# Deformable convolution block followed by attention and a top-two expert layer

A Trainium2 kernel in raw Bass, and a series of changes to it. Each change is traced through the code, then its result is given.

The convolution stage normalises eight images, computes per-tap offsets and masks, and samples values by matrix products with hat functions `a` (rows) and `b` (columns). For image i, TensorE runs nine `sample` batches into a ring of three `ps_t` tiles, VectorE's `weight` multiplies each half batch by `a_rep` into the `prod` ring, and TensorE's `reduce` sums those products in `ps_d`. Between batches TensorE runs `job` steps through the one bank `ps_m`: offsets, values and replicated rows of image i + 1, and the output of image i - 1. ScalarE copies out of PSUM and applies the hats, GpSimd forms low parts, tables and masked hats, and the sync queue fans `a` out to `a_rep`. Counting semaphores order everything, and a token stage then applies attention and the experts to `t_tok`.

## The inputs

The reference program's inputs, by name, type and shape:

~~~text
x: float32 [8, 16, 16, 64]
L0_conv_dw_w: float32 [3, 3, 1, 64]
L0_conv_dw_b: float32 [64]
L0_conv_om_w: float32 [64, 216]
L0_conv_om_b: float32 [216]
L0_conv_vp_w: float32 [64, 64]
L0_conv_vp_b: float32 [64]
L0_conv_op_w: float32 [64, 64]
L1_attn_Wq: float32 [64, 64]
L1_attn_bq: float32 [64]
L1_attn_Wk: float32 [64, 64]
L1_attn_bk: float32 [64]
L1_attn_Wv: float32 [64, 64]
L1_attn_bv: float32 [64]
L1_ffn_gate_w: float32 [64, 16]
L1_ffn_gate_b: float32 [16]
L1_ffn_w1: float32 [16, 64, 128]
L1_ffn_w2: float32 [16, 64, 128]
L1_ffn_w3: float32 [16, 128, 64]
~~~

## The kernel

This version passes the check below. Parts that the changes do not touch are left out, as marked.

~~~python
from contextlib import ExitStack
import concourse.bass as bass
from concourse import mybir
F32 = mybir.dt.float32
F32R = mybir.dt.float32r
BF16 = mybir.dt.bfloat16
ALU = mybir.AluOpType
ACT = mybir.ActivationFunctionType
AX_X = mybir.AxisListType.X
P = 128
IMAGES, H, W, C = 8, 16, 16, 64
PIX = H * W
TT = IMAGES * PIX // P
TPI = PIX // P
GROUPS = 8
GC = C // GROUPS
TAPS = 9
OFFSETS = 2 * TAPS
OMJ = 3 * TAPS
DUO = 2
DUOS = GROUPS // DUO
QUADS = 4
SLABS = IMAGES // 2
SELS = 9
ROWS = 120
BANK = 512
PAIRS = (TAPS + 1) // 2
BATCHES = TAPS
WPI = 2 * BATCHES
TRING, PROD, LAG = 3, 6, 2
EXPERTS, HIDDEN = 16, 128
SCALE = float(C) ** -0.5
GN_EPS, LN_EPS = 1e-5, 1e-5
def positive(value):
    return not isinstance(value, int) or value > 0
def count(eng, value):
    return value if isinstance(value, int) else eng.snap(value)
def spread(ap, dim, n):
    ap = ap.unsqueeze(dim)
    return ap.broadcast_to([n if k == dim else size for k, size in enumerate(ap.shape)])
KEEP = {"pair": P, "fold": 2 * 32, "rows": DUO, "vp_w": 2 * C, "vp_bias": DUO * GC, "op_w": C, "dw": TAPS,
        "dw_bias": 1, "om_b": QUADS, "kernel_at": QUADS}
START = {"om_w": QUADS * P, "sel": SELS * P, "grid": QUADS * PIX}
KEEP_COLS, START_COLS = sum(KEEP.values()), sum(START.values())
def columns(pack):
    ends, end = [], 0
    for width in pack.values():
        ends.append(slice(end, end + width))
        end += width
    return ends
def conv_stage(nc, d, t_tok, pack, pack_in):
    with ExitStack() as ctx:
        def sb(name, shape, dt=F32, where=ctx):
            return where.enter_context(nc.sbuf_tensor(name, shape, dt))
        def sem(name):
            return ctx.enter_context(nc.semaphore(name))
        keep = sb("keep", [P, KEEP_COLS])
        at = dict(zip(KEEP, columns(KEEP)))
        pair = keep[:, at["pair"]]
        fold = keep[:, at["fold"]].rearrange("p (h c) -> p h c", h=2)
        rows = keep[:, at["rows"]]
        vp_w = keep[:, at["vp_w"]].rearrange("p (h c) -> p h c", h=2)
        vp_bias = keep[:, at["vp_bias"]]
        op_w = keep[:, at["op_w"]]
        dw = keep[:, at["dw"]]
        dw_bias = keep[:, at["dw_bias"]]
        om_b = keep[:, at["om_b"]]
        kernel_at = keep[:, at["kernel_at"]]
        start = sb("start", [P, START_COLS])
        ahead = dict(zip(START, columns(START)))
        om_w = start[:, ahead["om_w"]].rearrange("p (q c) -> p q c", q=QUADS)
# ... lines 72 to 99 left out
        ps_t = [ctx.enter_context(nc.psum_tensor(f"ps_t{i}", [P, 2, BANK], F32)) for i in range(TRING)]
        ps_d = ctx.enter_context(nc.psum_tensor("ps_d", [P, BANK], F32))
        ps_m = ctx.enter_context(nc.psum_tensor("ps_m", [P, BANK], F32))
# ... lines 103 to 132 left out
        reduced = sem("reduced")
        d_copied = sem("d_copied")
        out_ps = sem("out_ps")
        t_done = sem("t_done")
        xview = d["x"].rearrange("n h w c -> (n h w) c").rearrange("(t p) c -> p t c", p=P)
        inner = lambda s: xpad[:, s, 1:H + 1, 1:W + 1]
        Y, X, M = 0, 1, 2
        REPS = [(Y, 0), (M, 0), (Y, 1), (M, 1), (X, 0), (Y, 2), (M, 2), (Y, 3), (M, 3), (Y, 4), (M, 4),
                (X, 1), (X, 2), (X, 3)]
        JOBS = [("om", 0), ("om", 1), ("v", 0)] + [("rep", r) for r in range(len(REPS))]
        JOBS.insert(2 * LAG + 1, ("out", 0))
        RESIDUAL_AT = 2 * LAG + 1
        TAPS_AT = (4, 5, 7, 8, 10, 11, 13, 14, 16)
        XV_AT = 6
        def pair_taps(k):
            return slice(2 * k, min(2 * k + 2, TAPS))
        def product(w, par):
            return prod[(WPI * par + w) % PROD]
        block = ctx.enter_context(nc.Block())
        @block.sync
        def _(sp):
            sp.dma_start(x_turned[:, :, :, :].rearrange("p s y x -> p (s y x)"), d["x_turned"]).then_inc(x_in, 16)
            sp.dma_start(keep[:, :], d["keep"]).then_inc(keep_in, 16)
            sp.dma_start(start[:, :], d["start"]).then_inc(start_in, 16)
            sp.dma_start(t_tok[:, :, :], xview).then_inc(tokens_in, 16)
            sp.dma_start(pack[:, :], d["attention"]).then_inc(pack_in, 16)
            def fill(n, par):
                used = count(sp, WPI * (n - 1))
                if positive(used):
                    sp.wait_ge(weighted, used)
                for k in range(PAIRS):
                    sp.wait_ge(a_done, PAIRS * n + k + 1)
                    for m in range(DUOS):
                        src = a[32 * m:32 * m + 32, pair_taps(k), :]
                        sp.dma_start(a_rep[par][:, m, pair_taps(k), :],
                                     src.unsqueeze(1).broadcast_to([32, 4, src.shape[1], PIX]))\
                          .then_inc(a_filled[k], 16)
            fill(0, 0)
            fill(1, 1)
            with sp.Fori(1, IMAGES // 2) as it:
                for par in range(2):
                    fill(2 * it + par, par)
        @block.tensor
        def _(pe):
            pe.wait_ge(keep_in, 16)
            pe.wait_ge(chan_stats, SLABS)
            pe.matmul(ps_m[:, 0:SLABS], pair, chan[:, :, 0], start=True, stop=True).then_inc(pair_sums, 1)
            pe.wait_ge(gn_steps, 4)
            pe.matmul(ps_m[:, SLABS:2 * SLABS], pair, gvar[:, :], start=True, stop=True).then_inc(pair_sums, 1)
            def offsets(half, n, slab, par):
                h = 64 * par
                if half == 0:
                    pe.wait_ge(taps_done, TAPS * (slab + 1))
                    if positive(n):
                        pe.wait_ge(rep_out, len(REPS) * n)
                else:
                    pe.wait_ge(om_copied, 2 * n + 1)
                for q in range(2):
                    mm = pe.matmul(ps_m[:, q * PIX:(q + 1) * PIX], om_w[h:h + 64, 2 * half + q, :],
                                   conv[h:h + 64, :, :].rearrange("p y x -> p (y x)"), start=True, stop=True)
                mm.then_inc(om_ps, 1)
            def values(n, slab, par):
                pe.wait_ge(om_copied, 2 * n + 2)
                pe.wait_ge(xv_ready, slab + 1)
                for y in range(H):
                    for m in range(DUOS):
                        mm = pe.matmul(ps_m[32 * m:32 * m + 32, 16 * y:16 * y + 16],
                                       xv[:, y, :, :].rearrange("p r x -> p (r x)"),
                                       vp_w[:, par, 16 * m:16 * m + 16],
                                       start=True, stop=True)
                mm.then_inc(v_ps, 1)
            def output(i, free_sem, free):
                pe.wait_ge(d_copied, i + 1)
                pe.wait_ge(free_sem, free)
                for t in range(TPI):
                    for h in range(2):
                        mm = pe.matmul(ps_m[:, t * C:(t + 1) * C],
                                       d_sb[:, h * PIX + t * P:h * PIX + (t + 1) * P], op_w,
                                       start=h == 0, stop=h == 1)
                mm.then_inc(out_ps, 1)
            def replicate(r, n, free_sem, free):
                kind, k = REPS[r]
                pe.wait_ge(free_sem, free)
                if r in (0, 5):
                    pe.wait_ge(om_low, 2 * n + (1 if r == 0 else 2))
                if k < PAIRS - 1:
                    parts = [(k, 2 * kind), (k, 2 * kind + 1)]
                else:
                    parts = [(0, 6), (1, 7)] if kind == Y else [(2, 8)]
                for s, (q, which) in enumerate(parts):
                    mm = pe.matmul(ps_m[:, s * PIX:(s + 1) * PIX], sel[:, which, :], om_r[:, q, :],
                                   start=True, stop=True)
                mm.then_inc(rep_ps, 1)
            def sample(v, i, par):
                if v == 0:
                    pe.wait_ge(vt_ready, i + 1)
                if v in (0, 2, 4, 6, 8):
                    pe.wait_ge(b_done, PAIRS * i + (1, 3, 4, 5, 2)[v // 2])
                if positive(WPI * i + 2 * v - 1):
                    pe.wait_ge(weighted, WPI * i + 2 * v - 1)
                for m in range(DUOS):
                    r = slice(32 * m, 32 * m + 32)
                    out = ps_t[(2 * v + m // 2) % TRING][:, m % 2, :]
                    if v < BATCHES - 1:
                        mm = pe.matmul(out, vt[par][r, v % 2, :, :, :].rearrange("p j y c -> p (j y c)"),
                                       b[par][r, pair_taps(v // 2), :].rearrange("p t x -> p (t x)"),
                                       start=True, stop=True)
                    else:
                        for h in range(2):
                            mm = pe.matmul(out[:, h * PIX:(h + 1) * PIX], vt[par][r, h, :, :, :].rearrange("p j y c -> p (j y c)"),
                                           b[par][r, TAPS - 1, :], start=True, stop=True)
                    if m % 2:
                        mm.then_inc(sampled, 1)
            def reduce(v, i, par):
                pe.wait_ge(weighted, WPI * i + 2 * v + 2)
                if v == 0:
                    if positive(i):
                        pe.wait_ge(d_copied, i)
                for m in range(DUOS):
                    r = slice(32 * m, 32 * m + 32)
                    p = product(2 * v + m // 2, par)[:, m % 2, :]
                    if v < BATCHES - 1:
                        mm = pe.matmul(ps_d[r, :], fold[:, v % 2, :], p, start=v == 0, stop=False,
                                       skip_group_check=True)
                    else:
                        for h in range(2):
                            mm = pe.matmul(ps_d[r, h * PIX:(h + 1) * PIX], fold[:, h, :],
                                           p[:, h * PIX:(h + 1) * PIX], start=False, stop=True,
                                           skip_group_check=True)
                mm.then_inc(reduced, 1)
            def freed(s, n, first_image):
                kind, r = JOBS[s]
                if kind == "om":
                    return om_copied, 2 * n + r + 1
                if kind == "v":
                    return v_done, n + 1
                if kind == "rep":
                    return rep_out, len(REPS) * n + r + 1
                return freed(s - 1, n, False) if first_image else (t_done, n - 1)
            def job(s, i, par, slab, made):
                n, npar = i + 1, 1 - par
                first_image = isinstance(i, int) and i == 0
                kind, r = JOBS[s]
                if kind == "out":
                    if not first_image:
                        output(i - 1, *(freed(s - 1, n, False) if made else (rep_out, len(REPS) * n)))
                elif made and kind == "om":
                    offsets(r, n, slab, npar)
                elif made and kind == "v":
                    values(n, slab, npar)
                elif made:
                    replicate(r, n, *freed(s - 1, n, first_image))
            def image(i, par, slab, made):
                first_image = isinstance(i, int) and i == 0
                for v in range(BATCHES):
                    sample(v, i, par)
                    job(2 * v, i, par, slab, made)
                    if v >= LAG:
                        reduce(v - LAG, i, par)
                    elif not first_image:
                        reduce(BATCHES + v - LAG, i - 1, 1 - par)
                    job(2 * v + 1, i, par, slab, made)
            pe.wait_ge(start_in, 16)
            pe.wait_ge(gn_steps, 5)
            offsets(0, 0, 0, 0)
            offsets(1, 0, 0, 0)
            values(0, 0, 0)
            pe.wait_ge(sel_ready, 1)
            for r in range(len(REPS)):
                replicate(r, 0, *((rep_out, r) if r else (v_done, 1)))
            image(0, 0, 0, True)
            image(1, 1, 1, True)
            with pe.Fori(1, IMAGES // 2 - 1) as it:
                image(2 * it, 0, it, True)
                image(2 * it + 1, 1, it + 1, True)
            image(IMAGES - 2, 0, SLABS - 1, True)
            image(IMAGES - 1, 1, SLABS, False)
            for v in range(BATCHES - LAG, BATCHES):
                reduce(v, IMAGES - 1, 1)
            output(IMAGES - 1, t_done, IMAGES - 1)
        @block.scalar
        def _(act):
            act.wait_ge(zeroed, 2)
            act.wait_ge(gn_steps, 6)
            for s in range(SLABS):
                act.wait_ge(x_in, 16)
                act.activation(inner(s), x_turned[:, s, :, :], ACT.Identity, bias=gshift[:, s:s + 1],
                               scale=grstd[:, s:s + 1]).then_inc(xn_ready, 1)
            def values_in(s):
                act.wait_ge(xn_ready, s + 1)
                if positive(2 * s):
                    act.wait_ge(v_ps, 2 * s)
                act.activation(xv[:, :, :, :], spread(inner(s), 2, DUO), ACT.Copy).then_inc(xv_ready, 1)
            def copy_offsets(half, n):
                act.wait_ge(om_ps, 2 * n + half + 1)
                if positive(2 * n + half - 1):
                    act.wait_ge(om_low, 2 * n + half - 1)
                for q in range(2):
                    op = act.activation(om_f[0:ROWS, 2 * half + q, :], ps_m[0:ROWS, q * PIX:(q + 1) * PIX],
                                        ACT.Identity, bias=om_bias[0:ROWS, 2 * half + q:2 * half + q + 1])
                op.then_inc(om_copied, 1)
            def high_offsets(half, n):
                act.wait_ge(om_copied, 2 * n + half + 1)
                if positive(len(REPS) * n):
                    act.wait_ge(rep_ps, len(REPS) * n)
                act.activation(om_r[0:ROWS, 2 * half:2 * half + 2, :], om_f[0:ROWS, 2 * half:2 * half + 2, :],
                               ACT.Copy).then_inc(om_high, 1)
            def copy_rep(r, n, par):
                kind, k = REPS[r]
                act.wait_ge(rep_ps, len(REPS) * n + r + 1)
                if kind == M:
                    if positive(PAIRS * n + k - 1):
                        act.wait_ge(a_done, PAIRS * n + k - 1)
                    wide = 2 if k < PAIRS - 1 else 1
                    act.activation(mask[(PAIRS * par + k) % 2][:, 0:wide, :].rearrange("p t x -> p (t x)"),
                                   ps_m[:, 0:wide * PIX], ACT.Copy).then_inc(rep_out, 1)
                    return
                if kind == Y and positive(n):
                    act.wait_ge(a_filled[k], 16 * DUOS * n)
                if kind == X and k == 0 and positive(WPI * (n - 1)):
                    act.wait_ge(sampled, WPI * (n - 1))
                if k < PAIRS - 1:
                    dst = a if kind == Y else b[par]
                    act.activation(dst[:, pair_taps(k), :].rearrange("p t x -> p (t x)"), ps_m[:, :], ACT.Abs)\
                       .then_inc(rep_out, 1)
                else:
                    act.activation(a[:, TAPS - 1, :], ps_m[:, 0:PIX], ACT.Abs)
                    act.activation(b[par][:, TAPS - 1, :], ps_m[:, PIX:2 * PIX], ACT.Abs).then_inc(rep_out, 1)
            def hat(r, n, par):
                kind, k = REPS[r]
                act.wait_ge(rep_out, len(REPS) * n + r + 1)
                for dst, done in ((a, a_hat), (b[par], b_done))[kind:(2 if k == PAIRS - 1 else kind + 1)]:
                    v = dst[:, pair_taps(k), :]
                    act.activation(v, v, ACT.Relu, bias=1.0, scale=-1.0).then_inc(done, 1)
            def copy_d(i):
                act.wait_ge(reduced, BATCHES * (i + 1))
                if positive(i):
                    act.wait_ge(out_ps, i)
                act.activation(d_sb[:, :], ps_d[:, :], ACT.Copy).then_inc(d_copied, 1)
            def reps(n, npar, slab):
                for r, (kind, k) in enumerate(REPS):
                    copy_rep(r, n, npar)
                    if r and REPS[r - 1][0] != M:
                        hat(r - 1, n, npar)
                    if r == XV_AT and slab is not None:
                        values_in(slab)
                hat(len(REPS) - 1, n, npar)
            def image(i, par, slab, made):
                n, npar = i + 1, 1 - par
                if made:
                    copy_offsets(0, n)
                    high_offsets(0, n)
                last = None if isinstance(i, int) and i == 0 else i - 1
                if LAG == 1 and last is not None:
                    copy_d(last)
                if made:
                    copy_offsets(1, n)
                    high_offsets(1, n)
                if LAG == 2 and last is not None:
                    copy_d(last)
                if made:
                    reps(n, npar, slab)
            values_in(0)
            act.wait_ge(start_in, 16)
            act.activation(sel[:, :, :].rearrange("p j c -> p (j c)"), sel_f, ACT.Copy).then_inc(sel_ready, 1)
            act.activation(om_r[96:P, :, :].rearrange("p q x -> p (q x)"), grid_f[96:P, :], ACT.Copy)\
               .then_inc(sel_ready, 1)
            act.wait_ge(sel_ready, 2)
            act.wait_ge(bias_ready, 1)
            copy_offsets(0, 0)
# ... lines 403 to 415 left out
        def _(dve):
# ... lines 417 to 425 left out
            dve.wait_ge(chan_stats, SLABS)
            dve.tensor_tensor(gdev[:, :], chan[:, :, 0], gmean[:, :], ALU.subtract).then_inc(gn_steps, 1)
            dve.wait_ge(gn_steps, 2)
            dve.tensor_tensor(gsq[:, :], gdev[:, :], gdev[:, :], ALU.mult).then_inc(gn_steps, 1)
            dve.wait_ge(gn_steps, 3)
            dve.tensor_tensor(gvar[:, :], gsq[:, :], chan[:, :, 1], ALU.add).then_inc(gn_steps, 1)
            dve.wait_ge(pair_sums, 2)
            dve.tensor_scalar(gvar_eps[:, :], ps_m[:, SLABS:2 * SLABS], GN_EPS, None, ALU.add).then_inc(gn_steps, 1)
            dve.wait_ge(keep_in, 16)
            dve.tensor_tensor(om_bias[:, :], om_b, kernel_at, ALU.add).then_inc(bias_ready, 1)
            dve.wait_ge(gn_pow, 1)
            dve.scalar_tensor_tensor(out=gshift[:, :], in0=gmean[:, :], scalar=-1.0, in1=grstd[:, :],
                                     op0=ALU.mult, op1=ALU.mult).then_inc(gn_steps, 1)
            def tap_step(tap, s):
                if tap == 0:
                    dve.wait_ge(xn_ready, s + 1)
                    if positive(4 * s):
                        dve.wait_ge(om_ps, 4 * s)
                if positive(TAPS * s + tap):
                    dve.wait_ge(taps_done, TAPS * s + tap)
                src = xpad[:, s, tap // 3:tap // 3 + H, tap % 3:tap % 3 + W]
                if tap == 0:
                    dve.tensor_scalar(conv[:, :, :], src, dw[:, 0:1], dw_bias[:, 0:1],
                                      ALU.mult, ALU.add).then_inc(taps_done, 1)
                else:
                    dve.scalar_tensor_tensor(out=conv[:, :, :], in0=src, scalar=dw[:, tap:tap + 1],
                                             in1=conv[:, :, :], op0=ALU.mult, op1=ALU.add)\
                       .then_inc(taps_done, 1)
            def v_out(n):
                dve.wait_ge(v_ps, n + 1)
                if positive(n):
                    dve.wait_ge(vt_ready, n)
                dve.tensor_tensor(v_sb[:, :, :, :].rearrange("p y j c -> p y (j c)"),
                                  ps_m[:, 0:PIX].rearrange("p (y c) -> p y c", y=H),
                                  spread(vp_bias, 1, H), ALU.add).then_inc(v_done, 1)
            def weight(w, i, par):
                dve.wait_ge(sampled, WPI * i + w + 1)
                v, h = divmod(w, 2)
                if w % 4 == 0:
                    dve.wait_ge(a_filled[v // 2], 16 * DUOS * (i + 1))
                if positive(BATCHES * i + (w - PROD) // 2 + 1):
                    dve.wait_ge(reduced, BATCHES * i + (w - PROD) // 2 + 1)
                t, p = ps_t[w % TRING], product(w, par)
                ms = slice(2 * h, 2 * h + 2)
                if v < BATCHES - 1:
                    dve.tensor_tensor(p[:, :, :], t[:, :, :],
                                      a_rep[par][:, ms, pair_taps(v // 2), :].rearrange("p m t x -> p m (t x)"),
                                      ALU.mult).then_inc(weighted, 1)
                else:
                    dve.tensor_tensor(p[:, :, :].rearrange("p m (h x) -> p m h x", h=2),
                                      t[:, :, :].rearrange("p m (h x) -> p m h x", h=2),
                                      spread(a_rep[par][:, ms, TAPS - 1, :], 2, 2), ALU.mult).then_inc(weighted, 1)
            def residual(i):
                if isinstance(i, int) and i == 0:
                    dve.wait_ge(tokens_in, 16)
                dve.wait_ge(out_ps, i + 1)
                t = t_tok[:, bass.ds(TPI * i, TPI), :].rearrange("p t c -> p (t c)")
                dve.tensor_tensor(t, ps_m[:, 0:TPI * C], t, ALU.add).then_inc(t_done, 1)
            def image(i, par, slab, made):
                for w in range(WPI):
                    weight(w, i, par)
                    if made and w == 2:
                        v_out(i + 1)
                    if w == RESIDUAL_AT and not (isinstance(i, int) and i == 0):
                        residual(i - 1)
                    if slab is not None and w in TAPS_AT:
                        tap_step(TAPS_AT.index(w), slab)
            for tap in range(TAPS):
                tap_step(tap, 0)
            v_out(0)
            image(0, 0, 1, True)
            image(1, 1, None, True)
            with dve.Fori(1, IMAGES // 2 - 1) as it:
# ... lines 499 to 502 left out
            residual(IMAGES - 1)
        @block.gpsimd
        def _(pool):
            pool.memset(minus_half[:, :], -0.5).then_inc(zeroed, 1)
            pool.memset(xpad[:, :, :, :], 0.0).then_inc(zeroed, 1)
            pool.wait_ge(zeroed, 2)
            pool.wait_ge(gn_steps, 5)
            pool.tensor_tensor(grstd[:, :], gvar_eps[:, :], minus_half[:, :], ALU.pow).then_inc(gn_pow, 1)
            def low_offsets(half, n):
                if half == 0 and positive(n):
                    pool.wait_ge(a_done, PAIRS * n)
                pool.wait_ge(om_high, 2 * n + half + 1)
                q = slice(2 * half, 2 * half + 2)
                pool.tensor_tensor(om_r[64:ROWS, q, :], om_f[64:ROWS, q, :], om_r[64:ROWS, q, :].bitcast(F32),
                                   ALU.subtract).then_inc(om_low, 1)
            def tables(n, par):
                pool.wait_ge(keep_in, 16)
                pool.wait_ge(om_low, 2 * n + 2)
                pool.wait_ge(v_done, n + 1)
                if positive(WPI * (n - 1)):
                    pool.wait_ge(sampled, WPI * (n - 1))
                for j in range(DUO):
                    op = pool.tensor_tensor(vt[par][:, :, j, :, :].rearrange("p h y c -> p y h c"),
                                            v_sb[:, :, j, :].rearrange("p y (h c) -> p y h c", h=2),
                                            spread(spread(spread(rows[:, j], 1, H), 2, 2), 3, 4), ALU.mult)
                op.then_inc(vt_ready, 1)
            def masked(k, n, par):
                pool.wait_ge(a_hat, PAIRS * n + k + 1)
                v = a[:, pair_taps(k), :]
                wide = 2 if k < PAIRS - 1 else 1
                pool.tensor_tensor(v, v, mask[(PAIRS * par + k) % 2][:, 0:wide, :], ALU.mult).then_inc(a_done, 1)
            def image(n, par):
                low_offsets(0, n)
                low_offsets(1, n)
                tables(n, par)
                for k in range(PAIRS):
                    masked(k, n, par)
            image(0, 0)
            image(1, 1)
            image(2, 0)
            with pool.Fori(1, IMAGES // 2 - 1) as it:
                image(2 * it + 1, 1)
                image(2 * it + 2, 0)
            image(IMAGES - 1, 1)
ATTENTION = {"q_w": P, "k_w": P, "v_w": C, "gate_w": EXPERTS, "ident": P, "q_bias": 1, "k_bias": 1,
             "v_bias": C, "gate_bias": EXPERTS, "join": C}
ATTENTION_COLS = sum(ATTENTION.values())
def token_stage(nc, d, out, t_tok, pack, pack_in):
    SLOTS = 8
    DUETS = EXPERTS // 2
    UNITS = EXPERTS * IMAGES
    FIRST = 3
    ROUNDS = FIRST + IMAGES
    FINISH = 4
    PIECE = EXPERTS // 4
    with ExitStack() as ctx:
        def sb(name, shape, dt=F32):
            return ctx.enter_context(nc.sbuf_tensor(name, shape, dt))
        def ps(name):
            return ctx.enter_context(nc.psum_tensor(name, [P, BANK], F32))
        def sem(name):
            return ctx.enter_context(nc.semaphore(name))
# ... lines 565 to 567 left out
        SPLIT = ("q_w", "k_w", "v_w", "gate_w")
# ... lines 569 to 676 left out
        TOP_STEPS = 9
        out_view = out.rearrange("n h w c -> (n h w) c").rearrange("(t p) c -> p t c", p=P)
        def duet_at(r, slot):
            p = DUETS * (r - FIRST) + slot
            return p if 0 <= p < DUETS * IMAGES else None
        def adds(p):
            return p - (p + DUETS - 1) // DUETS
        def stages(r):
            return [n if 0 <= n < IMAGES else None for n in (r, r - 1, r - 2, r - 3)]
        def piece_at(r, slot):
            places = [(0, 5), (0, 6), (0, 7), (1, 4), (1, 5), (1, 6), (2, 1), (2, 2)]
            return places.index((r, slot)) if (r, slot) in places else None
        block = ctx.enter_context(nc.Block())
        @block.sync
        def _(sp):
            for w, name, arrived in ((w_f[0], "w1", w1_in), (w_f[1], "w2", w2_in), (w3, "w3", w3_in),
                                     (select_f, "select", select_in)):
                sp.dma_start(w[:, :, :], d[name].rearrange("p (e h) -> p e h", e=w.shape[1])).then_inc(arrived, 16)
            for n in range(0, IMAGES, 2):
                sp.wait_ge(finished, n + 2)
                sp.dma_start(out_view[:, TPI * n:TPI * (n + 2), :],
                             t_tok[:, TPI * n:TPI * (n + 2), :]).then_inc(stored, 16)
            sp.wait_ge(stored, 16 * IMAGES // 2)
        @block.vector
        def _(dve):
# ... lines 702 to 706 left out
            def ln_moments(s, i):
                dve.wait_ge(ln_stat[s], 5 * i + 2)
                for t in range(TPI):
                    dve.bn_aggr(moments[s][:, t, :], stats[s][:, t, :]).then_inc(ln_stat[s], 1)
            def ln_variance(s, i):
                dve.wait_ge(ln_stat[s], 5 * i + 4)
                dve.tensor_scalar(var_eps[s][:, :], moments[s][:, :, 1], LN_EPS, None, ALU.add)\
                   .then_inc(ln_stat[s], 1)
# ... lines 715 to 723 left out
            def x_split(s, i):
                dve.wait_ge(x_high[s], i + 1)
                dve.tensor_tensor(xs[s][64:P, :], ps_x[s][64:P, :], xs[s][64:P, :].bitcast(F32), ALU.subtract)\
                   .then_inc(x_low[s], 1)
            def qkv_low(i):
# ... lines 729 to 736 left out
                if positive(i):
                    dve.wait_ge(o_ps, i)
                dve.tensor_tensor(v_sb[:, :, :], ps_v, spread(at["v_bias"], 1, TPI), ALU.add).then_inc(v_done, 1)
            def score_max(i):
                dve.wait_ge(s_ps, i + 1)
# ... lines 742 to 744 left out
            def score_negate(i):
                dve.wait_ge(max_step, 2 * i + 1)
                dve.tensor_scalar(ntop[:, :], top[:, :], -SCALE, None, ALU.mult).then_inc(max_step, 1)
            def invert_sums(i):
                dve.wait_ge(exp_done, TPI * (i + 1))
                dve.reciprocal(rsum[:, :], psum_row[:, :]).then_inc(rsum_done, 1)
            def add_values(i):
                dve.wait_ge(rsum_done, i + 1)
                dve.wait_ge(o_ps, i + 1)
                for t in range(TPI):
                    tok = t_tok[:, TPI * i + t, :]
                    dve.scalar_tensor_tensor(out=tok, in0=ps_o[:, t, :], scalar=rsum[:, t:t + 1], in1=tok,
                                             op0=ALU.mult, op1=ALU.add).then_inc(res_done, 1)
            def gate_logits(i):
                dve.wait_ge(g_ps, i + 1)
                dve.tensor_tensor(logit[:, :, :], ps_logit.rearrange("p (t e) -> p t e", t=TPI),
                                  spread(at["gate_bias"], 1, TPI), ALU.add).then_inc(g_step, 1)
            def gate_max(i):
                dve.wait_ge(g_step, 3 * i + 1)
                dve.tensor_reduce(ltop[:, :], logit[:, :, :], AX_X, ALU.max).then_inc(g_step, 1)
            def gate_negate(i):
                dve.wait_ge(g_step, 3 * i + 2)
                dve.tensor_scalar(nltop[:, :], ltop[:, :], -1.0, None, ALU.mult).then_inc(g_step, 1)
            def top_largest(i):
                dve.wait_ge(g_exp, TPI * (i + 1))
                for t in range(TPI):
                    dve.max(top8[:, t, :], gexp[:, t, 0:EXPERTS]).then_inc(d_step, 1)
            def top_sum(i):
                dve.wait_ge(d_step, TOP_STEPS * i + 2)
                dve.tensor_copy(top2[:, :, 0:2], top8[:, :, 0:2]).then_inc(d_step, 1)
                dve.tensor_tensor(tsum[:, :], top8[:, :, 0], top8[:, :, 1], ALU.add).then_inc(d_step, 1)
# ... lines 776 to 780 left out
            def top_keep(i):
                dve.wait_ge(d_step, TOP_STEPS * i + 7)
                dve.tensor_tensor(gsel[:, :, :], gexp[:, :, 0:EXPERTS], grest[:, :, 0:EXPERTS], ALU.subtract)\
                   .then_inc(d_step, 1)
# ... lines 785 to 816 left out
            def finish(n):
                dve.wait_ge(z_ps, n + 1)
                tokens = t_tok[:, TPI * n:TPI * (n + 1), :].rearrange("p t c -> p (t c)")
                dve.tensor_tensor(tokens, ps_z, tokens, ALU.add).then_inc(finished, 1)
# ... lines 821 to 890 left out
        def _(pool):
            pool.memset(minus_half[:, :], -0.5).then_inc(cleared, 1)
            pool.memset(gexp[:, :, EXPERTS:EXPERTS + 6], -1.0).then_inc(cleared, 1)
            pool.memset(top2[:, :, :], -1.0).then_inc(cleared, 1)
            pool.memset(grest[:, :, :], 0.0).then_inc(cleared, 1)
            pool.memset(spaced[:, :, :], 0.0).then_inc(cleared, 1)
            pool.wait_ge(cleared, 1)
            def power(s, i):
                pool.wait_ge(ln_stat[s], 5 * (i + 1))
                if positive(i):
                    pool.wait_ge(ln_done[s], i)
                pool.tensor_tensor(rstd[s][:, :], var_eps[s][:, :], minus_half[:, :], ALU.pow)\
                    .then_inc(ln_pow[s], 1)
            def keep_x(i):
                pool.wait_ge(x_low[1], i + 1)
                pool.tensor_copy(xf[:, PIX * i:PIX * (i + 1)], xs[1][:, :].bitcast(F32)).then_inc(xf_done, 1)
            def add(p):
                if p % DUETS:
                    sums = total[p // DUETS % 2]
                    pool.wait_ge(weighed, p + 1)
                    if positive(adds(p)):
                        pool.wait_ge(added, adds(p))
                    pool.tensor_tensor(sums[:, :], sums[:, :], share[p % 2][:, :], ALU.add).then_inc(added, 1)
            def low_piece(k):
                w, e = k // 4, PIECE * (k % 4)
                pool.wait_ge(piece_high, k + 1)
                pool.tensor_tensor(w_l[w][:, e:e + PIECE, :], w_f[w][:, e:e + PIECE, :],
                                   w_h[w][:, e:e + PIECE, :].bitcast(F32), ALU.subtract).then_inc(piece_low, 1)
            for r in range(ROUNDS):
                project, attend, gate, serve = stages(r)
                for slot in range(SLOTS):
                    p = duet_at(r, slot)
                    if p is not None and p >= 2:
                        add(p - 2)
                    if slot == 0 and gate is not None:
                        power(1, gate)
                    if slot == 0 and project is not None:
                        power(0, project)
                    if slot == 1 and gate is not None:
                        keep_x(gate)
                    if piece_at(r, slot) is not None:
                        low_piece(piece_at(r, slot))
            add(DUETS * IMAGES - 2)
            add(DUETS * IMAGES - 1)
# ... lines 935 to 981 left out
            def dispatch_high(i):
                act.wait_ge(d_ps, i + 1)
                act.activation(dispatch[:, PIX * i:PIX * (i + 1)], ps_d, ACT.Copy).then_inc(d_high, 1)
# ... lines 985 to 1028 left out
        def _(pe):
            pe.wait_ge(pack_in, 16)
            def turn(s, i):
# ... lines 1032 to 1035 left out
                if s == 0:
                    if positive(i):
                        pe.wait_ge(v_done, i)
                for t in range(TPI):
                    mm = pe.transpose(ps_x[s][:, t * P:(t + 1) * P],
# ... lines 1041 to 1077 left out
            def values(i):
                pe.wait_ge(p_done, i + 1)
                pe.wait_ge(v_done, i + 1)
                if positive(3 * i - 2):
                    pe.wait_ge(g_step, 3 * i - 2)
                for t in range(TPI):
                    for k in range(TPI):
                        mm = pe.matmul(ps_o[:, t, :], prob_t[:, k, t * P:(t + 1) * P], v_sb[:, k, :],
                                       start=k == 0, stop=k == TPI - 1)
                mm.then_inc(o_ps, 1)
# ... lines 1088 to 1114 left out
            def turn_dispatch(i):
                pe.wait_ge(d_step, TOP_STEPS * (i + 1))
                pe.wait_ge(res_done, TPI * min(i + 2, IMAGES))
                for t in range(TPI):
                    mm = pe.transpose(ps_d[:, t * P:(t + 1) * P], spaced[:, t, :], ident)
                mm.then_inc(d_ps, 1)
            def output(p):
                n = p // DUETS
                if p == 0:
                    pe.wait_ge(w3_in, 16)
                    pe.wait_ge(select_done, 1)
                if p % DUETS == 0:
                    pe.wait_ge(d_low, n + 1)
                if positive(p):
                    pe.wait_ge(weighed, p)
                if positive((p - FINISH + 1) // DUETS):
                    pe.wait_ge(finished, (p - FINISH + 1) // DUETS)
                pe.matmul(ps_f, select[:, p % DUETS, :], dispatch[:, PIX * n:PIX * (n + 1)], start=True, stop=True)
                pe.wait_ge(hidden_done, 2 * (p + 1))
                for k in range(2):
                    u = 2 * p + k
                    mm = pe.matmul(ps_y[64 * k:64 * k + 64, :], w3[:, u % EXPERTS, :], hidden[u % 4][:, :],
                                   start=True, stop=True)
                mm.then_inc(y_ps, 1)
            def turn_sum(n):
                pe.wait_ge(added, adds(DUETS * (n + 1)))
                pe.wait_ge(weighed, min(DUETS * (n + 1) + FINISH - 1, DUETS * IMAGES))
                for t in range(TPI):
                    mm = pe.matmul(ps_z[:, t * C:(t + 1) * C], total[n % 2][:, t * P:(t + 1) * P], at["join"],
# ... lines 1144 to 1215 left out
def places(q):
    y, x, m = 1, 0, 2
    rows = [(2 * q, y), (2 * q + 1, y), (2 * q, x), (2 * q + 1, x), (2 * q, m), (2 * q + 1, m)]
    return rows + ([(TAPS - 1, (y, x, m)[q])] if q < 3 else [])
def laid_out(inputs, np):
# ... lines 1221 to 1228 left out
        for r, (tap, kind) in enumerate(places(q)):
            j = 2 * TAPS + tap if kind == 2 else 2 * tap + kind
            for part in (0, 64):
                om_w[:, q, part + 8 * r:part + 8 * r + 8] = om[:, :, j]
                om_b[part + 8 * r:part + 8 * r + 8, q] = bias[:, j]
    op = f["L0_conv_op_w"].reshape(DUOS, DUO, 2, 4, C).transpose(0, 2, 1, 3, 4)
    op_w = np.zeros((DUOS, 32, C), op.dtype)
    op_w[:, 0:16] = op.reshape(DUOS, 16, C)
    vp_bias = np.repeat(f["L0_conv_vp_b"].reshape(DUOS, DUO * GC), 32, 0)
    vp_w = np.zeros((2, C, 2, C), f["L0_conv_vp_w"].dtype)
    vp_w[0, :, 0] = vp_w[1, :, 1] = f["L0_conv_vp_w"]
    vp_w = vp_w.reshape(P, -1)
    x_turned = f["x"].reshape(SLABS, 2, PIX, C).transpose(1, 3, 0, 2).reshape(P, -1)
    four = lambda m: np.ascontiguousarray(np.tile(m, (2, 2)))
    return {
        "q_w": four(f["L1_attn_Wq"].T), "k_w": four(f["L1_attn_Wk"].T), "v_w": twice(f["L1_attn_Wv"].T),
        "q_bias": twice(f["L1_attn_bq"].reshape(C, 1)), "k_bias": twice(f["L1_attn_bk"].reshape(C, 1)),
        "v_bias": rows(f["L1_attn_bv"]), "gate_w": twice(f["L1_ffn_gate_w"]), "gate_bias": rows(f["L1_ffn_gate_b"]),
        "w1": twice(f["L1_ffn_w1"].transpose(1, 0, 2).reshape(C, -1)),
        "w2": twice(f["L1_ffn_w2"].transpose(1, 0, 2).reshape(C, -1)),
        "w3": np.ascontiguousarray(f["L1_ffn_w3"].transpose(1, 0, 2).reshape(HIDDEN, -1)),
        "x": f["x"], "x_turned": np.ascontiguousarray(x_turned),
        "dw": twice(f["L0_conv_dw_w"].reshape(TAPS, C).T), "dw_bias": twice(f["L0_conv_dw_b"].reshape(C, 1)),
        "om_w": twice(om_w.reshape(C, -1)), "om_b": om_b, "vp_w": vp_w,
        "vp_bias": np.ascontiguousarray(vp_bias), "op_w": op_w.reshape(P, C),
    }
def packed(arrays, np):
    packs = {"keep": KEEP, "start": START, "attention": ATTENTION}
    members = {name for pack in packs.values() for name in pack}
    side = {p: np.ascontiguousarray(np.concatenate([arrays[n] for n in pack], 1)) for p, pack in packs.items()}
    return {**{n: a for n, a in arrays.items() if n not in members}, **side}
def program(nc, d, out):
    with ExitStack() as ctx:
        t_tok = ctx.enter_context(nc.sbuf_tensor("t_tok", [P, TT, C], F32))
        pack = ctx.enter_context(nc.sbuf_tensor("attention_pack", [P, ATTENTION_COLS], F32))
        pack_in = ctx.enter_context(nc.semaphore("pack_in"))
        conv_stage(nc, d, t_tok, pack, pack_in)
        token_stage(nc, d, out, t_tok, pack, pack_in)
def kernel(**inputs):
# ... lines 1268 to 1272 left out
    d = {name: nc.dram_tensor(f"in_{name}", a.shape, mybir.dt.from_np(a.dtype), kind="ExternalInput").ap()
         for name, a in arrays.items()}
    out = nc.dram_tensor("out", (IMAGES, H, W, C), F32, kind="ExternalOutput").ap()
# ... lines 1276 to 1279 left out
~~~

## The check

Each version is built for the chip and then run in the instruction-level simulator with its race detector on. The run must end, and the outputs must be finite and agree with the reference within bounds. A version can fail by a data race (a PSUM bank conflict among them), a semaphore race, a deadlock, NaN or inf, wrong values, a read of memory that it has not written, or a refusal by the build. The simulator fills memory that was never written with NaN and refuses most reads of bytes that still belong to an earlier tile.

## Change 1, to the kernel above

~~~diff
--- before.py
+++ after.py
@@ -27,7 +27,7 @@
 PAIRS = (TAPS + 1) // 2
 BATCHES = TAPS
 WPI = 2 * BATCHES
-TRING, PROD, LAG = 3, 6, 2
+TRING, PROD, LAG = 3, 4, 1
 EXPERTS, HIDDEN = 16, 128
 SCALE = float(C) ** -0.5
 GN_EPS, LN_EPS = 1e-5, 1e-5
@@ -509,25 +509,26 @@
             pool.wait_ge(gn_steps, 5)
             pool.tensor_tensor(grstd[:, :], gvar_eps[:, :], minus_half[:, :], ALU.pow).then_inc(gn_pow, 1)
             def low_offsets(half, n):
-                if half == 0 and positive(n):
-                    pool.wait_ge(a_done, PAIRS * n)
                 pool.wait_ge(om_high, 2 * n + half + 1)
                 q = slice(2 * half, 2 * half + 2)
                 pool.tensor_tensor(om_r[64:ROWS, q, :], om_f[64:ROWS, q, :], om_r[64:ROWS, q, :].bitcast(F32),
                                    ALU.subtract).then_inc(om_low, 1)
             def tables(n, par):
-                pool.wait_ge(keep_in, 16)
-                pool.wait_ge(om_low, 2 * n + 2)
                 pool.wait_ge(v_done, n + 1)
                 if positive(WPI * (n - 1)):
                     pool.wait_ge(sampled, WPI * (n - 1))
                 for j in range(DUO):
-                    op = pool.tensor_tensor(vt[par][:, :, j, :, :].rearrange("p h y c -> p y h c"),
+                    op = pool.tensor_scalar(vt[par][:, :, j, :, :].rearrange("p h y c -> p y h c"),
                                             v_sb[:, :, j, :].rearrange("p y (h c) -> p y h c", h=2),
-                                            spread(spread(spread(rows[:, j], 1, H), 2, 2), 3, 4), ALU.mult)
+                                            rows[:, j:j + 1], None, ALU.mult)
                 op.then_inc(vt_ready, 1)
+            def hat_y(k, n):
+                pool.wait_ge(rep_out, len(REPS) * n + REPS.index((Y, k)) + 1)
+                v = a[:, pair_taps(k), :]
+                pool.tensor_scalar(v, v, 1.0, 1.0, ALU.min, ALU.subtract).then_inc(a_hat, 1)
             def masked(k, n, par):
                 pool.wait_ge(a_hat, PAIRS * n + k + 1)
+                pool.wait_ge(rep_out, len(REPS) * n + REPS.index((M, k)) + 1)
                 v = a[:, pair_taps(k), :]
                 wide = 2 if k < PAIRS - 1 else 1
                 pool.tensor_tensor(v, v, mask[(PAIRS * par + k) % 2][:, 0:wide, :], ALU.mult).then_inc(a_done, 1)
~~~

This change sets PROD to 4 and LAG to 1, drops Pool waits on a_done, keep_in and om_low, rewrites the multiply in tables, defines hat_y and makes masked wait on rep_out. Two things are to be checked: whether the remaining waits order every access to rows, om_r and a, and whether each prod slot is reduced before weight rewrites it.

`rows` lies in `keep`. Pool passes `gn_steps` 5 only after the `gvar_eps` step, which waits for `pair_sums` 2, and those matmuls follow TensorE's own `keep_in` wait, so `rows` is ordered. `hat_y` is never called, so `a` still passes from `hat` through `a_hat` to `masked`.

`low_offsets(1, 0)` works on partitions 64 to 119 of `om_r` and `om_f`; `tables` follows on all 128. For images 0 and 1 `tables` now waits for `v_done` alone, which comes from `values` and `v_out`, and neither waits for `om_low`. By the Trainium skill's GPSIMD Engine Reference, consecutive Pool instructions are no barrier between Q7 cores. The first instruction starts at partition 64 and the second at partition 0, and the simulator counts the cores from an instruction's first partition, so two different cores can read the same 16 partitions at once. Dropping `a_done` opens the same gap between `masked(4, n - 1)` and `low_offsets(0, n)`, but only from image 1; image 0 meets the first.

The prod ring holds: 36 % 4 = 0, and `(w - PROD) // 2 + 1` counts the batch that used the slot four products earlier. The Pool overlap is a race.

Verdict: it fails with a data race.

Result: the version failed with a data race.

~~~text
RaceCondition: Serialization hazard (Pool instruction with Q7 core 0 reading SBUF partitions 64-79 then Pool instruction with Q7 core 4 reading SBUF partitions 64-79): the earlier instruction is Pool instruction #10 and engine Pool is only synchronized with Pool instructions through #8 when the current instruction issues; two Q7 cores both reading, or both writing, the same 16 SBUF partitions at the same time can corrupt data and hang the Pool engine (seen on trn2 hardware). Make the Pool engine wait for the earlier instruction's completion before it issues the current one.
Earlier instruction:
I-3073 :  PL TensorTensor wait:S[om_high]>=2 out=[dt.float32r@om_r_set+66048:[[1024, 56], [1, 512]]] in=[dt.float32@om_f_set+66048:[[1024, 56], [1, 512]], dt.float32@om_r_set+66048:[[1024, 56], [1, 512]]] op=AluOpType.subtract  update:S[om_low]++1
[cut]
~~~

## Change 2, to the kernel above

~~~diff
--- before.py
+++ after.py
@@ -27,7 +27,7 @@
 PAIRS = (TAPS + 1) // 2
 BATCHES = TAPS
 WPI = 2 * BATCHES
-TRING, PROD, LAG = 3, 6, 2
+TRING, PROD, LAG = 3, 8, 2
 EXPERTS, HIDDEN = 16, 128
 SCALE = float(C) ** -0.5
 GN_EPS, LN_EPS = 1e-5, 1e-5
~~~

This change raises PROD from 6 to 8, so the ring of prod buffers between weight and reduce has eight slots. Two things are to be checked: whether the larger prod ring fits in SBUF beside the other buffers, and whether the slot that product picks was last read by a reduce covered by weight's wait on reduced, across image boundaries too.

A slot receives the product of one `ps_t` tile, 2 x 512 values, so at four bytes it takes 4 KiB per partition and the two new slots add 8 KiB. Eight slots make 32 KiB beside 72 KiB for the two `a_rep` buffers; size is not what decides here.

`product` picks `prod[(WPI * par + w) % PROD]`, with `par` only 0 or 1. Two images write 36 products: 36 % 6 = 0, but 36 % 8 = 4, so image 2 restarts at slot 0 where a continuous ring would stand at slot 4. Image 1 uses slot 0 at w = 6 and w = 14, and w = 14 belongs to batch 7, whose `reduce` brings `reduced` to 9 + 8 = 17.

`weight(0, 2, 0)` writes slot 0 after `sampled` 37 and `reduced` 18 + (0 - 8) // 2 + 1 = 15. TensorE issues `reduce(7, 1, 1)` only after `sample(0, 2, 0)`, whose first half already gives `sampled` 37. VectorE can overwrite the product while TensorE has still to read it: a data race.

Verdict: it fails with a data race.

Result: the version failed with a data race.

~~~text
RaceCondition: Single-core race (core 0)
WRITE(prod0) without proper synchronization with prior op READ(prod0) which is PE instruction #446, but this WRITE is only synchronized with PE instructions through #441.
Prior Instruction I-798 :  PE Matmult wait:S[weighted]>=R[PE_tmp_795] out=[dt.float32@ps_d_set:[[512, 32], [1, 512]]] in=[dt.float32@prod0_set:[[1024, 128], [1, 512]], dt.float32@keep_set+160:[[420, 128], [1, 32]]] start_tensor_calc=False stop_tensor_calc=False tile_size=(128, 32) tile_position=(0, 0) 
Current Instruction I-2579 : DVE TensorTensor wait:S[reduced]>=R[DVE_tmp_2576] out=[dt.float32@prod0_set:[[1024, 128], [1, 1024]]] in=[dt.float32@ps_t0_set:[[1024, 128], [1, 1024]], dt.float32@a_rep0_set:[[9216, 128], [2304, 2], [1, 512]]] op=AluOpType.mult  update:S[weighted]++1
~~~

## Change 3, to the kernel above

~~~diff
--- before.py
+++ after.py
@@ -27,7 +27,7 @@
 PAIRS = (TAPS + 1) // 2
 BATCHES = TAPS
 WPI = 2 * BATCHES
-TRING, PROD, LAG = 3, 6, 2
+TRING, PROD, LAG = 3, 4, 1
 EXPERTS, HIDDEN = 16, 128
 SCALE = float(C) ** -0.5
 GN_EPS, LN_EPS = 1e-5, 1e-5
@@ -307,8 +307,7 @@
                 image(2 * it + 1, 1, it + 1, True)
             image(IMAGES - 2, 0, SLABS - 1, True)
             image(IMAGES - 1, 1, SLABS, False)
-            for v in range(BATCHES - LAG, BATCHES):
-                reduce(v, IMAGES - 1, 1)
+            reduce(BATCHES - 1, IMAGES - 1, 1)
             output(IMAGES - 1, t_done, IMAGES - 1)
         @block.scalar
         def _(act):
~~~

This change shortens the prod ring to four slots, lets reduce trail sample by one batch instead of two, and writes the closing reduce as a single call. Two things are to be checked: whether weight's wait on reduced protects each of the four prod slots, and whether the earlier copy_d, output and residual can all proceed without a circular wait.

`weight` writes product 18i + w into `prod[(WPI * par + w) % PROD]`. Since 36 % 4 = 0, restarting `par` every two images keeps the ring continuous, and the slot's earlier product is 18i + w - 4, of batch 9i + (w - 4) // 2. The wait asks for `reduced` at that number plus one, so `reduce` has read the slot. TensorE can supply it: before `sample(v)` it has issued `reduce(v - 2)`, and the weights of batch v - 1 need no more.

In round 0, `reduce(8, i - 1)` stands ahead of `offsets(1, n)`, so `copy_d(i - 1)`, placed by `LAG == 1` between the two offset copies, finds `reduced` 9i. Then `om_copied` 2n + 2 lets `values` run, and `v_out` follows `weight(2)`, which needs only `reduced` 9i and `sample(1)`. `output(i - 1)` at job 3 takes that `v_done`; `residual`, at `RESIDUAL_AT` = 3, takes `out_ps` i; replicate 0 takes `t_done` i. Each wait points to work already issued or unblocked.

With LAG at 1, `range(BATCHES - LAG, BATCHES)` would be `range(8, 9)`, exactly the single closing call.

Verdict: it passes the check.

Result: the version passed the check.

## Change 4, on top of change 3

~~~diff
--- before.py
+++ after.py
@@ -139,9 +139,6 @@
         Y, X, M = 0, 1, 2
         REPS = [(Y, 0), (M, 0), (Y, 1), (M, 1), (X, 0), (Y, 2), (M, 2), (Y, 3), (M, 3), (Y, 4), (M, 4),
                 (X, 1), (X, 2), (X, 3)]
-        JOBS = [("om", 0), ("om", 1), ("v", 0)] + [("rep", r) for r in range(len(REPS))]
-        JOBS.insert(2 * LAG + 1, ("out", 0))
-        RESIDUAL_AT = 2 * LAG + 1
         TAPS_AT = (4, 5, 7, 8, 10, 11, 13, 14, 16)
         XV_AT = 6
         def pair_taps(k):
@@ -210,9 +207,14 @@
                                        d_sb[:, h * PIX + t * P:h * PIX + (t + 1) * P], op_w,
                                        start=h == 0, stop=h == 1)
                 mm.then_inc(out_ps, 1)
-            def replicate(r, n, free_sem, free):
+            def replicate(r, n):
                 kind, k = REPS[r]
-                pe.wait_ge(free_sem, free)
+                if r:
+                    pe.wait_ge(rep_out, len(REPS) * n + r)
+                elif isinstance(n, int) and n < 2:
+                    pe.wait_ge(v_done, n + 1)
+                else:
+                    pe.wait_ge(t_done, n - 1)
                 if r in (0, 5):
                     pe.wait_ge(om_low, 2 * n + (1 if r == 0 else 2))
                 if k < PAIRS - 1:
@@ -260,37 +262,30 @@
                                            p[:, h * PIX:(h + 1) * PIX], start=False, stop=True,
                                            skip_group_check=True)
                 mm.then_inc(reduced, 1)
-            def freed(s, n, first_image):
-                kind, r = JOBS[s]
-                if kind == "om":
-                    return om_copied, 2 * n + r + 1
-                if kind == "v":
-                    return v_done, n + 1
-                if kind == "rep":
-                    return rep_out, len(REPS) * n + r + 1
-                return freed(s - 1, n, False) if first_image else (t_done, n - 1)
             def job(s, i, par, slab, made):
                 n, npar = i + 1, 1 - par
                 first_image = isinstance(i, int) and i == 0
-                kind, r = JOBS[s]
-                if kind == "out":
+                if s == 3:
                     if not first_image:
-                        output(i - 1, *(freed(s - 1, n, False) if made else (rep_out, len(REPS) * n)))
-                elif made and kind == "om":
-                    offsets(r, n, slab, npar)
-                elif made and kind == "v":
+                        if made:
+                            output(i - 1, v_done, n + 1)
+                        else:
+                            output(i - 1, rep_out, len(REPS) * n)
+                elif made and s < 2:
+                    offsets(s, n, slab, npar)
+                elif made and s == 2:
                     values(n, slab, npar)
                 elif made:
-                    replicate(r, n, *freed(s - 1, n, first_image))
+                    replicate(s - 4, n)
             def image(i, par, slab, made):
                 first_image = isinstance(i, int) and i == 0
                 for v in range(BATCHES):
                     sample(v, i, par)
                     job(2 * v, i, par, slab, made)
-                    if v >= LAG:
-                        reduce(v - LAG, i, par)
+                    if v:
+                        reduce(v - 1, i, par)
                     elif not first_image:
-                        reduce(BATCHES + v - LAG, i - 1, 1 - par)
+                        reduce(BATCHES - 1, i - 1, 1 - par)
                     job(2 * v + 1, i, par, slab, made)
             pe.wait_ge(start_in, 16)
             pe.wait_ge(gn_steps, 5)
@@ -299,7 +294,7 @@
             values(0, 0, 0)
             pe.wait_ge(sel_ready, 1)
             for r in range(len(REPS)):
-                replicate(r, 0, *((rep_out, r) if r else (v_done, 1)))
+                replicate(r, 0)
             image(0, 0, 0, True)
             image(1, 1, 1, True)
             with pe.Fori(1, IMAGES // 2 - 1) as it:
@@ -381,15 +376,11 @@
                 if made:
                     copy_offsets(0, n)
                     high_offsets(0, n)
-                last = None if isinstance(i, int) and i == 0 else i - 1
-                if LAG == 1 and last is not None:
-                    copy_d(last)
+                if not (isinstance(i, int) and i == 0):
+                    copy_d(i - 1)
                 if made:
                     copy_offsets(1, n)
                     high_offsets(1, n)
-                if LAG == 2 and last is not None:
-                    copy_d(last)
-                if made:
                     reps(n, npar, slab)
             values_in(0)
             act.wait_ge(start_in, 16)
@@ -485,7 +476,7 @@
                     weight(w, i, par)
                     if made and w == 2:
                         v_out(i + 1)
-                    if w == RESIDUAL_AT and not (isinstance(i, int) and i == 0):
+                    if w == 3 and not (isinstance(i, int) and i == 0):
                         residual(i - 1)
                     if slab is not None and w in TAPS_AT:
                         tap_step(TAPS_AT.index(w), slab)
~~~

This change removes JOBS, RESIDUAL_AT and freed, and writes the job order, the waits of replicate and output, and the place of copy_d out for a lag of one. Two things are to be checked: whether every write to ps_m by replicate and output waits for the previous contents' last reader, and whether job(s) still issues each replicate index exactly once per image.

`replicate` for r > 0 waits for `rep_out` at 14n + r, the copy of replicate r - 1. For r = 0 and n < 2 the bank holds `values(n)`, read by `v_out`, and the wait is `v_done` n + 1. From n = 2 it holds `output(n - 2)`, read by `residual(n - 2)`, the (n - 1)th increment of `t_done`, which is the count awaited. `output(i - 1, v_done, n + 1)` follows `values(n)` and its reader. In image 7 nothing is made, the bank last held replicate 13 of image 7, and `len(REPS) * n` = 112 counts all eight images; the closing call waits for `t_done` 7.

`image` calls `job` for s = 0 to 17. s = 0 and 1 go to `offsets`, 2 to `values`, 3 to `output`, and 4 to 17 to `replicate(s - 4, n)`, so r runs from 0 to 13 once, the fourteen entries of `REPS`.

`reduce(BATCHES - 1, i - 1, 1 - par)` precedes job 1, so `copy_d(i - 1)` between the two offset copies is fed before `offsets(1, n)` needs anything from ScalarE. `residual` at w = 3 follows `v_out` at w = 2, matching jobs 2 and 3.

Verdict: it passes the check.

Result: the version passed the check.

## Change 5, on top of change 4

~~~diff
--- before.py
+++ after.py
@@ -27,7 +27,7 @@
 PAIRS = (TAPS + 1) // 2
 BATCHES = TAPS
 WPI = 2 * BATCHES
-TRING, PROD, LAG = 3, 4, 1
+TRING, PROD = 3, 4
 EXPERTS, HIDDEN = 16, 128
 SCALE = float(C) ** -0.5
 GN_EPS, LN_EPS = 1e-5, 1e-5
@@ -506,18 +506,24 @@
                 pool.tensor_tensor(om_r[64:ROWS, q, :], om_f[64:ROWS, q, :], om_r[64:ROWS, q, :].bitcast(F32),
                                    ALU.subtract).then_inc(om_low, 1)
             def tables(n, par):
+                there, low, used = count(pool, n + 1), count(pool, 2 * n + 2), count(pool, WPI * (n - 1))
                 pool.wait_ge(keep_in, 16)
-                pool.wait_ge(om_low, 2 * n + 2)
-                pool.wait_ge(v_done, n + 1)
-                if positive(WPI * (n - 1)):
-                    pool.wait_ge(sampled, WPI * (n - 1))
+                pool.wait_ge(om_low, low)
+                pool.wait_ge(v_done, there)
+                if positive(used):
+                    pool.wait_ge(sampled, used)
                 for j in range(DUO):
-                    op = pool.tensor_tensor(vt[par][:, :, j, :, :].rearrange("p h y c -> p y h c"),
+                    op = pool.tensor_scalar(vt[par][:, :, j, :, :].rearrange("p h y c -> p y h c"),
                                             v_sb[:, :, j, :].rearrange("p y (h c) -> p y h c", h=2),
-                                            spread(spread(spread(rows[:, j], 1, H), 2, 2), 3, 4), ALU.mult)
+                                            rows[:, j:j + 1], None, ALU.mult)
                 op.then_inc(vt_ready, 1)
+            def hat_y(k, n):
+                pool.wait_ge(rep_out, len(REPS) * n + REPS.index((Y, k)) + 1)
+                v = a[:, pair_taps(k), :]
+                pool.tensor_scalar(v, v, 1.0, 1.0, ALU.min, ALU.subtract).then_inc(a_hat, 1)
             def masked(k, n, par):
                 pool.wait_ge(a_hat, PAIRS * n + k + 1)
+                pool.wait_ge(rep_out, len(REPS) * n + REPS.index((M, k)) + 1)
                 v = a[:, pair_taps(k), :]
                 wide = 2 if k < PAIRS - 1 else 1
                 pool.tensor_tensor(v, v, mask[(PAIRS * par + k) % 2][:, 0:wide, :], ALU.mult).then_inc(a_done, 1)
@@ -526,6 +532,7 @@
                 low_offsets(1, n)
                 tables(n, par)
                 for k in range(PAIRS):
+                    hat_y(k, n)
                     masked(k, n, par)
             image(0, 0)
             image(1, 1)
~~~

This change removes LAG, snaps the wait counts in tables, multiplies there by a per-partition scalar, and has Pool call a new hat_y before each masked. Two things are to be checked: whether tables fills vt with the same values under the same ordering, and whether a's hat is applied once per pair, with a_hat and the accesses by hat, hat_y and masked ordered.

`tables` multiplies the same `v_sb` view by `rows[:, j:j + 1]`, one value per partition, which is what the triple `spread` repeated along the free dims. The snapped counts equal the old expressions: `used` is -18 and 0 for images 0 and 1, skipped by `positive`, then 18 for image 2. The `om_low` wait still stands ahead, so `vt` is filled as in the version it starts from.

`hat_y(k, n)` waits for `rep_out` to reach the copy of (Y, k), then rewrites `a[:, pair_taps(k), :]` in place. ScalarE's `reps` is untouched and still calls `hat(r - 1, n, npar)` for each Y entry; `hat` waits for the same `rep_out` count and rewrites the same slice. For pair 0 both wait for 14n + 1, and the `copy_rep` of (M, 0) between copy and hat asks Pool only for `a_done` 5n - 1. Nothing orders Pool's write against ScalarE's read.

The values would be wrong too: one order gives 2 - min(v, 1), the other -min(v, 1), and `a_hat` rises ten per image where `masked` counts five. The unordered access is met first, during the run and before any output is compared.

Verdict: it fails with a data race.

Result: the version failed with a data race.

~~~text
RaceCondition: Single-core race (core 0)
READ(a) without proper synchronization with prior op WRITE(a) which is Pool instruction #13, but this READ is only synchronized with Pool instructions through #9.
Prior Instruction I-3080 :  PL TensorScalarPtr wait:S[rep_out]>=1 out=[dt.float32@a_set:[[2304, 128], [1, 512]]] in=[dt.float32@a_set:[[2304, 128], [1, 512]], 1, 1] op0=AluOpType.min reverse0=False op1=AluOpType.subtract reverse1=False apply_transpose=False is_tensor_scalar_addr=False is_scalar_tensor_tensor=False is_tensor_tensor_scan=False negate_second_output=False  update:S[a_hat]++1
Current Instruction I-1798 : ACT Activation wait:S[rep_out]>=1 out=[dt.float32@a_set:[[2304, 128], [1, 512]]] in=[dt.float32@a_set:[[2304, 128], [1, 512]], 1, -1, 0] func=ActivationFunctionType.Relu  update:S[a_hat]++1
~~~

## Change 6, on top of change 4

~~~diff
--- before.py
+++ after.py
@@ -27,7 +27,7 @@
 PAIRS = (TAPS + 1) // 2
 BATCHES = TAPS
 WPI = 2 * BATCHES
-TRING, PROD, LAG = 3, 4, 1
+TRING, PROD = 3, 4
 EXPERTS, HIDDEN = 16, 128
 SCALE = float(C) ** -0.5
 GN_EPS, LN_EPS = 1e-5, 1e-5
@@ -38,7 +38,7 @@
 def spread(ap, dim, n):
     ap = ap.unsqueeze(dim)
     return ap.broadcast_to([n if k == dim else size for k, size in enumerate(ap.shape)])
-KEEP = {"pair": P, "fold": 2 * 32, "rows": DUO, "vp_w": 2 * C, "vp_bias": DUO * GC, "op_w": C, "dw": TAPS,
+KEEP = {"pair": P, "fold": 2 * 32, "rows": DUO, "vp_w": C, "vp_bias": DUO * GC, "op_w": C, "dw": TAPS,
         "dw_bias": 1, "om_b": QUADS, "kernel_at": QUADS}
 START = {"om_w": QUADS * P, "sel": SELS * P, "grid": QUADS * PIX}
 KEEP_COLS, START_COLS = sum(KEEP.values()), sum(START.values())
@@ -59,7 +59,7 @@
         pair = keep[:, at["pair"]]
         fold = keep[:, at["fold"]].rearrange("p (h c) -> p h c", h=2)
         rows = keep[:, at["rows"]]
-        vp_w = keep[:, at["vp_w"]].rearrange("p (h c) -> p h c", h=2)
+        vp_w = keep[:, at["vp_w"]]
         vp_bias = keep[:, at["vp_bias"]]
         op_w = keep[:, at["op_w"]]
         dw = keep[:, at["dw"]]
@@ -139,6 +139,7 @@
         Y, X, M = 0, 1, 2
         REPS = [(Y, 0), (M, 0), (Y, 1), (M, 1), (X, 0), (Y, 2), (M, 2), (Y, 3), (M, 3), (Y, 4), (M, 4),
                 (X, 1), (X, 2), (X, 3)]
+        HATS_AT = {5: 4, 10: 9, 12: 11, 13: 12}
         TAPS_AT = (4, 5, 7, 8, 10, 11, 13, 14, 16)
         XV_AT = 6
         def pair_taps(k):
@@ -189,13 +190,16 @@
                                    conv[h:h + 64, :, :].rearrange("p y x -> p (y x)"), start=True, stop=True)
                 mm.then_inc(om_ps, 1)
             def values(n, slab, par):
-                pe.wait_ge(om_copied, 2 * n + 2)
-                pe.wait_ge(xv_ready, slab + 1)
+                h = 64 * par
+                free, there = count(pe, 2 * n + 2), count(pe, slab + 1)
+                pe.wait_ge(keep_in, 16)
+                pe.wait_ge(om_copied, free)
+                pe.wait_ge(xv_ready, there)
                 for y in range(H):
                     for m in range(DUOS):
                         mm = pe.matmul(ps_m[32 * m:32 * m + 32, 16 * y:16 * y + 16],
-                                       xv[:, y, :, :].rearrange("p r x -> p (r x)"),
-                                       vp_w[:, par, 16 * m:16 * m + 16],
+                                       xv[h:h + 64, y, :, :].rearrange("p r x -> p (r x)"),
+                                       vp_w[h:h + 64, 16 * m:16 * m + 16],
                                        start=True, stop=True)
                 mm.then_inc(v_ps, 1)
             def output(i, free_sem, free):
@@ -506,18 +510,24 @@
                 pool.tensor_tensor(om_r[64:ROWS, q, :], om_f[64:ROWS, q, :], om_r[64:ROWS, q, :].bitcast(F32),
                                    ALU.subtract).then_inc(om_low, 1)
             def tables(n, par):
+                there, low, used = count(pool, n + 1), count(pool, 2 * n + 2), count(pool, WPI * (n - 1))
                 pool.wait_ge(keep_in, 16)
-                pool.wait_ge(om_low, 2 * n + 2)
-                pool.wait_ge(v_done, n + 1)
-                if positive(WPI * (n - 1)):
-                    pool.wait_ge(sampled, WPI * (n - 1))
+                pool.wait_ge(om_low, low)
+                pool.wait_ge(v_done, there)
+                if positive(used):
+                    pool.wait_ge(sampled, used)
                 for j in range(DUO):
-                    op = pool.tensor_tensor(vt[par][:, :, j, :, :].rearrange("p h y c -> p y h c"),
+                    op = pool.tensor_scalar(vt[par][:, :, j, :, :].rearrange("p h y c -> p y h c"),
                                             v_sb[:, :, j, :].rearrange("p y (h c) -> p y h c", h=2),
-                                            spread(spread(spread(rows[:, j], 1, H), 2, 2), 3, 4), ALU.mult)
+                                            rows[:, j:j + 1], None, ALU.mult)
                 op.then_inc(vt_ready, 1)
+            def hat_y(k, n):
+                pool.wait_ge(rep_out, len(REPS) * n + REPS.index((Y, k)) + 1)
+                v = a[:, pair_taps(k), :]
+                pool.tensor_scalar(v, v, 1.0, 1.0, ALU.min, ALU.subtract).then_inc(a_hat, 1)
             def masked(k, n, par):
                 pool.wait_ge(a_hat, PAIRS * n + k + 1)
+                pool.wait_ge(rep_out, len(REPS) * n + REPS.index((M, k)) + 1)
                 v = a[:, pair_taps(k), :]
                 wide = 2 if k < PAIRS - 1 else 1
                 pool.tensor_tensor(v, v, mask[(PAIRS * par + k) % 2][:, 0:wide, :], ALU.mult).then_inc(a_done, 1)
@@ -526,6 +536,7 @@
                 low_offsets(1, n)
                 tables(n, par)
                 for k in range(PAIRS):
+                    hat_y(k, n)
                     masked(k, n, par)
             image(0, 0)
             image(1, 1)
@@ -1225,9 +1236,6 @@
     op_w = np.zeros((DUOS, 32, C), op.dtype)
     op_w[:, 0:16] = op.reshape(DUOS, 16, C)
     vp_bias = np.repeat(f["L0_conv_vp_b"].reshape(DUOS, DUO * GC), 32, 0)
-    vp_w = np.zeros((2, C, 2, C), f["L0_conv_vp_w"].dtype)
-    vp_w[0, :, 0] = vp_w[1, :, 1] = f["L0_conv_vp_w"]
-    vp_w = vp_w.reshape(P, -1)
     x_turned = f["x"].reshape(SLABS, 2, PIX, C).transpose(1, 3, 0, 2).reshape(P, -1)
     four = lambda m: np.ascontiguousarray(np.tile(m, (2, 2)))
     return {
@@ -1239,7 +1247,7 @@
         "w3": np.ascontiguousarray(f["L1_ffn_w3"].transpose(1, 0, 2).reshape(HIDDEN, -1)),
         "x": f["x"], "x_turned": np.ascontiguousarray(x_turned),
         "dw": twice(f["L0_conv_dw_w"].reshape(TAPS, C).T), "dw_bias": twice(f["L0_conv_dw_b"].reshape(C, 1)),
-        "om_w": twice(om_w.reshape(C, -1)), "om_b": om_b, "vp_w": vp_w,
+        "om_w": twice(om_w.reshape(C, -1)), "om_b": om_b, "vp_w": twice(f["L0_conv_vp_w"]),
         "vp_bias": np.ascontiguousarray(vp_bias), "op_w": op_w.reshape(P, C),
     }
 def packed(arrays, np):
~~~

This change contracts values over one 64-partition half with a narrower vp_w, adds HATS_AT, rewrites tables with tensor_scalar, and calls a new hat_y on Pool before masked. Two things are to be checked: whether hat, hat_y and masked access a in order, with a_hat counting one hat per pair, and whether xv and vp_w rows h:h+64 hold the right image and weights.

On ScalarE, `reps` keeps its line `if r and REPS[r - 1][0] != M:`, so after the copy of (M, 0) it calls `hat(0, n, npar)`, which waits for `rep_out` 14n + 1 and applies Relu in place to `a[:, pair_taps(0), :]`. The new dict `HATS_AT` does not enter that condition. Pool's `image` now calls `hat_y(0, n)`, which waits for `rep_out` 14n + 1 as well and rewrites the same slice in place. Before that `hat`, ScalarE waits for no Pool semaphore that covers `hat_y(0, n)`, and `hat_y` does not wait for `a_hat`.

So Pool's write and ScalarE's read of `a` overlap freely: a data race. `a_hat` also gains two per pair against `masked`'s 5n + k + 1, and hatting twice gives 2 - min(v, 1) or -min(v, 1); the race comes first, at pair 0, ahead of any comparison of values.

`x_turned` puts image 2 * slab + par on partitions 64 * par onwards, and the old `vp_w[:, par]` was zero on the other half. Contracting rows `h:h + 64` drops only those zeros, and 16m + 16 ends at 64 columns, so `values` keeps its sums.

Verdict: it fails with a data race.

Result: the version failed with a data race.

~~~text
RaceCondition: Single-core race (core 0)
READ(a) without proper synchronization with prior op WRITE(a) which is Pool instruction #13, but this READ is only synchronized with Pool instructions through #9.
Prior Instruction I-3086 :  PL TensorScalarPtr wait:S[rep_out]>=1 out=[dt.float32@a_set:[[2304, 128], [1, 512]]] in=[dt.float32@a_set:[[2304, 128], [1, 512]], 1, 1] op0=AluOpType.min reverse0=False op1=AluOpType.subtract reverse1=False apply_transpose=False is_tensor_scalar_addr=False is_scalar_tensor_tensor=False is_tensor_tensor_scan=False negate_second_output=False  update:S[a_hat]++1
Current Instruction I-1804 : ACT Activation wait:S[rep_out]>=1 out=[dt.float32@a_set:[[2304, 128], [1, 512]]] in=[dt.float32@a_set:[[2304, 128], [1, 512]], 1, -1, 0] func=ActivationFunctionType.Relu  update:S[a_hat]++1
~~~
